# A change to a kernel

A Trainium2 kernel in Tile for eight cores. Each change is traced through the code before it is run; then its result is given, and at the end why.

## The inputs

From the reference program:

~~~python
kernel_name = 'mk_seq_postln_d1_jaxref_r8_3449e5'
~~~

The reference program's inputs, by name, type and shape, before any split over the cores:

~~~text
L0_attn_x: bfloat16 [2, 1024, 256]
L0_attn_Wq: bfloat16 [256, 256]
L0_attn_Wk: bfloat16 [256, 64]
L0_attn_Wv: bfloat16 [256, 64]
L0_attn_Wo: bfloat16 [256, 256]
L0_ffn_router_w: bfloat16 [8, 256]
L0_ffn_gate_up_proj: bfloat16 [8, 256, 1024]
L0_ffn_down_proj: bfloat16 [8, 512, 256]
L0_ffn_shared_gate_w: bfloat16 [256, 512]
L0_ffn_shared_up_w: bfloat16 [256, 512]
L0_ffn_shared_down_w: bfloat16 [512, 256]
~~~

## The kernel

This version passes the check below.

~~~python
import numpy as np
import concourse.bass as bass
import concourse.tile as tile
from concourse import mybir
BF = mybir.dt.bfloat16
F32 = mybir.dt.float32
U32 = mybir.dt.uint32
OP = mybir.AluOpType
AF = mybir.ActivationFunctionType
AX = mybir.AxisListType
ET = mybir.EngineType
SLOPES = [2.0 ** (-0.5 * (i + 1)) for i in range(4)]
NBLK = [2, 2, 3, 3]
STEPS = [(0, 0), (1, 0), (2, 0), (3, 0), (0, 1), (1, 1), (2, 1), (3, 1), (2, 2), (3, 2)]
CAP = 64
def input_shard_spec():
    return {"L0_attn_x": ("core_a", None, None)}
def _consts():
    c = np.zeros((8, 128, 16), np.float32)
    p = np.arange(128, dtype=np.float64)
    for i, (g, d) in enumerate(STEPS):
        c[:, :, i] = (SLOPES[g] * (p - 64 - 128 * d)).astype(np.float32)
    c[:, :, 10] = (np.arange(8) % 4 != 0).astype(np.float32)[:, None]
    c[:, :, 11] = 1e-5
    return c
def kernel(tc, ins, outs):
    nc = tc.nc
    x = ins["L0_attn_x"]
    out = outs[0]
    V, S, G, T = nc.vector, nc.scalar, nc.gpsimd, nc.tensor
    cdram = nc.inline_tensor(_consts(), name="kconst")
    with tc.sbuf_pool(name="sb", bufs=1) as P, tc.sbuf_pool(name="wk", bufs=3) as W, tc.psum_pool(
        name="pss", bufs=2
    ) as PS, tc.psum_pool(name="pso", bufs=2) as PO, tc.psum_pool(name="psm", bufs=2) as PM, tc.manual_schedule(
        engines={ET.PE, ET.Activation, ET.DVE, ET.Pool, ET.SP}
    ):
        wq = P.tile([128, 2, 256], BF, name="wq")
        wk = P.tile([128, 2, 64], BF, name="wk")
        wv = P.tile([128, 2, 64], BF, name="wv")
        wo = P.tile([128, 2, 256], BF, name="wo")
        rw = P.tile([8, 256], BF, name="rw")
        sgw = P.tile([128, 2, 512], BF, name="sgw")
        suw = P.tile([128, 2, 512], BF, name="suw")
        sdw = P.tile([128, 4, 256], BF, name="sdw")
        gu = P.tile([128, 8, 2, 1024], BF, name="gu")
        dn = P.tile([128, 8, 4, 256], BF, name="dn")
        xo = P.tile([128, 2, 256], BF, name="xo")
        xh = P.tile([128, 2, 256], BF, name="xh")
        cst = P.tile([128, 16], F32, name="cst")
        kn = lambda ap: ap.rearrange("(n p) d -> p n d", p=128)
        nc.scalar.dma_start(out=wq[:], in_=kn(ins["L0_attn_Wq"]))
        nc.scalar.dma_start(out=wk[:], in_=kn(ins["L0_attn_Wk"]))
        nc.scalar.dma_start(out=wv[:], in_=kn(ins["L0_attn_Wv"]))
        S.preload_act_table_set("natural_log_exp_and_others")
        pid_sp = nc.sync.partition_id()
        r_sp = nc.sync.snap(pid_sp % 4)
        nc.sync.dma_start(out=xo[:], in_=kn(x[0, bass.ds(r_sp * 256, 256), :]))
        nc.sync.dma_start(out=xh[:], in_=kn(x[0, bass.ds(((r_sp + 3) % 4) * 256, 256), :]))
        nc.sync.dma_start(out=cst[:], in_=cdram[bass.ds(pid_sp, 1)].rearrange("o p f -> (o p) f"))
        nc.sync.dma_start(out=wo[:], in_=kn(ins["L0_attn_Wo"]))
        nc.sync.dma_start(out=rw[:], in_=ins["L0_ffn_router_w"][:, :])
        nc.sync.dma_start(out=sgw[:], in_=kn(ins["L0_ffn_shared_gate_w"]))
        nc.sync.dma_start(out=suw[:], in_=kn(ins["L0_ffn_shared_up_w"]))
        nc.sync.dma_start(out=sdw[:], in_=kn(ins["L0_ffn_shared_down_w"]))
        for e in range(8):
            nc.sync.dma_start(out=gu[:, e], in_=kn(ins["L0_ffn_gate_up_proj"][e]))
            nc.sync.dma_start(out=dn[:, e], in_=kn(ins["L0_ffn_down_proj"][e]))
        ident = P.tile([128, 128], BF, name="ident")
        tri = P.tile([128, 128], BF, name="tri")
        upx = P.tile([128, 128], BF, name="upx")
        onesb = P.tile([128, 128], BF, name="onesb")
        G.memset(onesb[:], 1.0)
        G.affine_select(out=ident[:], in_=onesb[:], pattern=[[-1, 128]], compare_op=OP.is_equal, fill=0.0, base=0, channel_multiplier=1)
        G.affine_select(out=tri[:], in_=onesb[:], pattern=[[1, 128]], compare_op=OP.is_ge, fill=0.0, base=0, channel_multiplier=-1)
        G.affine_select(out=upx[:], in_=onesb[:], pattern=[[1, 128]], compare_op=OP.is_gt, fill=0.0, base=0, channel_multiplier=-1)
        io512 = P.tile([128, 512], BF, name="io512")
        G.iota(io512[:], pattern=[[1, 512]], base=-256, channel_multiplier=0, allow_small_or_imprecise_dtypes=True)
        eoff = P.tile([128, 16], BF, name="eoff")
        G.iota(eoff[:], pattern=[[0, 2], [CAP, 8]], base=-256, channel_multiplier=0, allow_small_or_imprecise_dtypes=True)
        junk = P.tile([128, 512], BF, name="junk")
        wqp = P.tile([128, 2, 2, 4, 4, 32], BF, name="wqp")
        wkp = P.tile([128, 2, 2, 4, 32], BF, name="wkp")
        wva = P.tile([128, 2, 4, 17], BF, name="wva")
        xT = P.tile([128, 2, 512], BF, name="xT")
        V.memset(junk[:].bitcast(U32), 0)
        V.memset(wqp[:].rearrange("p l k j g d -> p (l k j g d)").bitcast(U32), 0)
        V.memset(wkp[:].rearrange("p l k g d -> p (l k g d)").bitcast(U32), 0)
        V.memset(wva[:], 0.0)
        def warm(n, w=512):
            jp = PM.tile([128, 512], F32, name="jp", tag="m")
            for _ in range(n):
                T.matmul(jp[:, 0:w], onesb[:], junk[:, 0:w], start=True, stop=True)
        warm(6)
        for k in range(2):
            wqv = wq[:, k, :].rearrange("p (g j d) -> p j g d", g=4, j=4)
            V.tensor_copy(wqp[:, 0, k, :, :, 0:16], wqv)
            V.tensor_copy(wqp[:, 1, k, :, 2:4, 0:16], wqv[:, :, 0:2])
            V.tensor_copy(wqp[:, 1, k, :, 0:2, 0:16], wqv[:, :, 2:4])
        wkv = wk[:].rearrange("p k (g d) -> p k g d", g=4)
        V.tensor_copy(wkp[:, 0, :, :, 0:16], wkv)
        V.tensor_copy(wkp[:, 1, :, 2:4, 0:16], wkv[:, :, 0:2])
        V.tensor_copy(wkp[:, 1, :, 0:2, 0:16], wkv[:, :, 2:4])
        V.tensor_copy(wva[:, :, :, 0:16], wv[:].rearrange("p k (g d) -> p k g d", g=4))
        for i, xx in enumerate((xo, xh)):
            tp = PO.tile([128, 2, 256], BF, name="tp", tag="o")
            for h in range(2):
                for n in range(2):
                    T.transpose(tp[:, h, n * 128 : n * 128 + 128], xx[:, n, h * 128 : h * 128 + 128], ident[:])
            (V.tensor_copy if i == 0 else S.copy)(xT[:, :, 256 - 256 * i : 512 - 256 * i], tp[:])
        kT = [P.tile([128, 384], BF, name=f"kT{t}") for t in range(2)]
        qT = [P.tile([128, 4, 128], BF, name=f"qT{t}") for t in range(2)]
        warm(1)
        for t in range(2):
            qps = PS.tile([128, 4, 128], F32, name="qps", tag="s")
            for j in range(4):
                for k in range(2):
                    T.matmul(qps[:, j, :], wqp[:, t, k, j].rearrange("p g d -> p (g d)"), xT[:, k, 256 + 128 * t : 384 + 128 * t], start=k == 0, stop=k == 1)
            (V.tensor_copy if t == 0 else S.copy)(qT[t][:], qps[:])
        for t in range(2):
            kps = PM.tile([128, 384], F32, name="kps", tag="m")
            for k in range(2):
                T.matmul(kps[:], wkp[:, t, k].rearrange("p g d -> p (g d)"), xT[:, k, 128 * t : 384 + 128 * t], start=k == 0, stop=k == 1)
            (V.tensor_copy if t == 0 else S.copy)(kT[t][:], kps[:])
        vps = PM.tile([128, 4, 4, 17], F32, name="vps", tag="m")
        va = P.tile([128, 4, 4, 17], BF, name="va")
        def v_proj():
            for b in range(4):
                for k in range(2):
                    T.matmul(vps[:, b].rearrange("p g d -> p (g d)"), xT[:, k, 128 * b : 128 * b + 128], wva[:, k].rearrange("p g d -> p (g d)"), start=k == 0, stop=k == 1)
            V.tensor_scalar(va[:, 0:2], vps[:, 0:2], cst[:, 10:11], None, OP.mult)
            V.tensor_copy(va[:, 2:4], vps[:, 2:4])
            V.tensor_copy(va[:, 0:2, :, 16:17], cst[:, 10:11, None, None].to_broadcast([128, 2, 4, 1]))
            V.memset(va[:, 2:4, :, 16:17], 1.0)
        o = [PO.tile([128, 16, 17], F32, name=f"o{t}", tag="o") for t in range(2)]
        first = [True, True]
        pts = {}
        def s_step(i):
            gi, d = STEPS[i]
            s = PS.tile([128, 2, 512], F32, name="s", tag="s")
            for t in range(2):
                st = 32 * ((gi + 2 * t) % 4)
                T.matmul(s[:, t, :], kT[t][st : st + 16, (2 - d) * 128 : (3 - d) * 128], qT[t][st : st + 16, :, :], start=True, stop=True)
            pt = W.tile([128, 2, 4, 128], BF, name="pt")
            S.activation(pt[:].rearrange("p t j q -> p (t j q)"), s[:].rearrange("p t c -> p (t c)"), AF.Exp, bias=cst[:, i : i + 1], scale=0.25)
            pts[i] = pt
        def mask(i):
            if STEPS[i][1] == 0:
                pv = pts[i][:].rearrange("p t j q -> p (t j) q")
                V.tensor_tensor(pv, pv, tri[:, None, :].to_broadcast([128, 8, 128]), OP.mult)
        def av_step(i):
            gi, d = STEPS[i]
            for t in range(2):
                for j in range(4):
                    T.matmul(o[t][:, 4 * gi + j, :], pts[i][:, t, j, :], va[:, 2 + t - d, gi, :], start=first[t], stop=i == 9, skip_group_check=True)
                    first[t] = False
        s_step(0)
        s_step(1)
        v_proj()
        rwT = P.tile([128, 2, 8], BF, name="rwT")
        rwc = P.tile([128, 2, 8], F32, name="rwc")
        rwp = P.tile([128, 2, 2, 8], BF, name="rwp")
        rtp = PM.tile([128, 2, 8], BF, name="rtp", tag="m")
        for k in range(2):
            T.transpose(rtp[:, k, :], rw[:, k * 128 : k * 128 + 128], ident[0:8, 0:8])
        V.tensor_copy(rwT[:], rtp[:])
        swp = PM.tile([128, 8], F32, name="swp", tag="m")
        for k in range(2):
            T.matmul(swp[:], onesb[:], rwT[:, k, :], start=k == 0, stop=k == 1)
        for k in range(2):
            V.scalar_tensor_tensor(rwc[:, k, :], swp[:], -1.0 / 256.0, rwT[:, k, :], OP.mult, OP.add)
        G.tensor_copy(rwp[:, 0], rwc[:])
        G.tensor_tensor(rwp[:, 1], rwc[:], rwp[:, 0], OP.subtract)
        for i in range(2, 10):
            mask(i - 2)
            s_step(i)
            av_step(i - 2)
            if i > 4:
                warm(1)
        mask(8)
        av_step(8)
        av_step(9)
        warm(2)
        yps = [PS.tile([128, 256], F32, name=f"yps{t}", tag="s") for t in range(2)]
        rhi = P.tile([128, 2, 2, 128], BF, name="rhi")
        rlo = P.tile([128, 2, 2, 128], BF, name="rlo")
        onT = []
        recs = []
        for t in range(2):
            rec = W.tile([128, 16], F32, name="rec")
            V.reciprocal(rec[:], o[t][:, :, 16])
            recs.append(rec)
        for t in range(2):
            on = W.tile([128, 16, 16], BF, name="on")
            V.tensor_tensor(on[:], o[t][:, :, 0:16], recs[t][:, :, None].to_broadcast([128, 16, 16]), OP.mult)
            otp = PM.tile([128, 2, 128], BF, name="otp", tag="m")
            onf = on[:].rearrange("p h d -> p (h d)")
            for k in range(2):
                T.transpose(otp[:, k, :], onf[:, k * 128 : k * 128 + 128], ident[:])
            oT = W.tile([128, 2, 128], BF, name="oT")
            S.copy(oT[:], otp[:])
            onT.append(oT)
        lg = PM.tile([128, 2, 8], F32, name="lg", tag="m")
        rTs = []
        for t in range(2):
            rT = PO.tile([128, 2, 128], F32, name="rT", tag="o")
            for h in range(2):
                T.matmul(rT[:, h, :], ident[:], xT[:, h, 256 + 128 * t : 384 + 128 * t], start=True, stop=False)
                for k in range(2):
                    T.matmul(rT[:, h, :], wo[:, k, h * 128 : h * 128 + 128], onT[t][:, k, :], start=False, stop=k == 1)
            S.copy(rhi[:, t], rT[:])
            V.tensor_tensor(rlo[:, t], rT[:], rhi[:, t], OP.subtract)
        for t in range(2):
            T.matmul(yps[t][:], ident[:], xo[:, t, :], start=True, stop=False)
            for k in range(2):
                T.matmul(yps[t][:], onT[t][:, k, :], wo[:, k, :], start=False, stop=k == 1)
        st = P.tile([128, 2, V.BN_STATS_DIM], F32, name="st")
        mv = P.tile([128, 2, V.BN_AGGR_DIM], F32, name="mv")
        rs = P.tile([128, 2], F32, name="rs")
        nb = P.tile([128, 2], F32, name="nb")
        mx = P.tile([128, 2, 1], F32, name="mx")
        oh = P.tile([128, 2, 8], BF, name="oh")
        for t in range(2):
            for n, (src, wi) in enumerate(((rhi, 0), (rhi, 1), (rlo, 0))):
                for k in range(2):
                    T.matmul(lg[:, t, :], src[:, t, k, :], rwp[:, wi, k, :], start=n + k == 0, stop=n + k == 3)
        warm(1)
        V.bn_stats(st[:, 0, :], yps[0][:])
        V.tensor_reduce(mx[:], lg[:], AX.X, OP.max)
        V.tensor_tensor(oh[:], lg[:], mx[:].to_broadcast([128, 2, 8]), OP.is_ge)
        pre = PM.tile([128, 2, 8], F32, name="pre", tag="m")
        pf = pre[:].rearrange("p t e -> p (t e)")
        T.matmul(pf, onesb[0:1, :], eoff[0:1, :], start=True, stop=False)
        T.matmul(pre[:, 1, :], onesb[:], oh[:, 0, :], start=False, stop=False, skip_group_check=True)
        T.matmul(pf, upx[:], oh[:].rearrange("p t e -> p (t e)"), start=False, stop=True)
        V.bn_stats(st[:, 1, :], yps[1][:])
        for t in range(2):
            V.bn_aggr(mv[:, t, :], st[:, t, :])
        S.activation(rs[:], mv[:, :, 1], AF.Ln, bias=cst[:, 11:12])
        S.activation(rs[:], rs[:], AF.Exp, scale=-0.5)
        pos = P.tile([128, 2], F32, name="pos")
        pj = P.tile([128, 2, 8], F32, name="pj")
        pm = P.tile([128, 2, 512], BF, name="pm")
        for t in range(2):
            V.scalar_tensor_tensor(pj[:, t, :], pre[:, t, :], 1.0, oh[:, t, :], OP.mult, OP.mult, accum_out=pos[:, t : t + 1])
        V.scalar_tensor_tensor(nb[:], mv[:, :, 0], -1.0, rs[:], OP.mult, OP.mult)
        mlg = P.tile([128, 2], F32, name="mlg")
        V.tensor_tensor(mlg[:], mx[:, :, 0], rs[:], OP.mult)
        x1b = P.tile([128, 2, 256], BF, name="x1b")
        for t in range(2):
            S.activation(x1b[:, t, :], yps[t][:], AF.Identity, bias=nb[:, t : t + 1], scale=rs[:, t : t + 1])
        th = P.tile([128, 2], F32, name="th")
        S.activation(th[:], mlg[:], AF.Exp, scale=-1.0)
        S.preload_act_table_set("silu_and_others")
        V.tensor_scalar(pm[:, 0, :], io512[:], pos[:, 0:1], None, OP.is_equal)
        V.tensor_scalar(pm[:, 1, :], io512[:], pos[:, 1:2], None, OP.is_equal)
        warm(2)
        xtp = PM.tile([128, 2, 256], BF, name="xtp", tag="m")
        for t in range(2):
            for k in range(2):
                T.transpose(xtp[:, k, t * 128 : t * 128 + 128], x1b[:, t, k * 128 : k * 128 + 128], ident[:])
        x1T = P.tile([128, 2, 256], BF, name="x1T")
        V.tensor_scalar(th[:], th[:], 1.0, None, OP.add)
        V.reciprocal(th[:], th[:])
        x1s = P.tile([128, 2, 256], BF, name="x1s")
        for t in range(2):
            V.tensor_scalar(x1s[:, t, :], x1b[:, t, :], th[:, t : t + 1], None, OP.mult)
        V.tensor_copy(x1T[:], xtp[:])
        gps = PS.tile([128, 4, 256], F32, name="gps", tag="s")
        ups = PS.tile([128, 4, 256], F32, name="ups", tag="s")
        sg = P.tile([128, 4, 256], BF, name="sg")
        sa = P.tile([128, 4, 256], BF, name="sa")
        xs = P.tile([128, 2, 512], BF, name="xs")
        ops = [PO.tile([128, 256], F32, name=f"ops{t}", tag="o") for t in range(2)]
        def shared(w, ps):
            for f in range(4):
                for k in range(2):
                    T.matmul(ps[:, f, :], w[:, k, f * 128 : f * 128 + 128], x1T[:, k, :], start=k == 0, stop=k == 1)
        xps = [PM.tile([128, 512], F32, name=f"xps{k}", tag="m") for k in range(2)]
        for k in range(2):
            for t in range(2):
                T.matmul(xps[k][:], x1s[:, t, k * 128 : k * 128 + 128], pm[:, t, :], start=t == 0, stop=t == 1)
        S.copy(xs[:, 0, :], xps[0][:])
        V.tensor_copy(xs[:, 1, :], xps[1][:])
        pmT = P.tile([128, 4, 256], BF, name="pmT")
        ptp = PM.tile([128, 4, 256], BF, name="ptp", tag="m")
        shared(sgw, gps)
        S.activation(sg[:], gps[:], AF.Silu)
        shared(suw, ups)
        for c in range(4):
            for t in range(2):
                T.transpose(ptp[:, c, t * 128 : t * 128 + 128], pm[:, t, c * 128 : c * 128 + 128], ident[:])
        ys = P.tile([128, 4, 256], BF, name="ys")
        eas = {}
        def gu_step(pr):
            gp = PS.tile([128, 2, 2, 256], F32, name="gp", tag="s")
            for el in range(2):
                e = 2 * pr + el
                for c in range(8):
                    for k in range(2):
                        T.matmul(
                            gp[:, el, c // 4, (c % 4) * CAP : (c % 4 + 1) * CAP],
                            gu[:, e, k, c * 128 : c * 128 + 128],
                            xs[:, k, e * CAP : e * CAP + CAP],
                            start=k == 0,
                            stop=k == 1,
                        )
            eg = W.tile([128, 2, 256], BF, name="eg")
            ea = W.tile([128, 2, 256], BF, name="ea")
            S.activation(eg[:], gp[:, :, 0, :], AF.Silu)
            V.tensor_tensor(ea[:], gp[:, :, 1, :], eg[:], OP.mult)
            eas[pr] = ea
        def dn_step(pr):
            yp = PM.tile([128, 256], F32, name="yp", tag="m")
            for f in range(4):
                for el in range(2):
                    T.matmul(yp[el * 64 : el * 64 + 64, :], eas[pr][:, el, f * CAP : f * CAP + CAP], dn[:, 2 * pr + el, f, :], start=f == 0, stop=f == 3, skip_group_check=True)
            S.copy(ys[:, pr, :], yp[:])
        def comb(c, t):
            T.matmul(ops[t][:], pmT[:, c, t * 128 : t * 128 + 128], ys[:, c, :], start=False, stop=c == 3, skip_group_check=True)
        V.tensor_tensor(sa[:], ups[:], sg[:], OP.mult)
        gu_step(0)
        S.copy(pmT[:], ptp[:])
        gu_step(1)
        for t in range(2):
            T.matmul(ops[t][:], ident[:], x1b[:, t, :], start=True, stop=False, skip_group_check=True)
            for f in range(4):
                T.matmul(ops[t][:], sa[:, f, t * 128 : t * 128 + 128], sdw[:, f, :], start=False, stop=False, skip_group_check=True)
        dn_step(0)
        gu_step(2)
        dn_step(1)
        gu_step(3)
        S.preload_act_table_set("natural_log_exp_and_others")
        dn_step(2)
        for c in range(2):
            for t in range(2):
                comb(c, t)
        dn_step(3)
        for t in range(2):
            comb(2, t)
        for t in range(2):
            comb(3, t)
        x2 = [P.tile([128, 256], BF, name=f"x2{t}") for t in range(2)]
        ev = [P.tile([128, 8, 256], BF, name=f"ev{t}") for t in range(2)]
        ov = out[:].flatten_outer_dims().rearrange("(r n p) d -> n p r d", r=8, p=128)
        st2 = P.tile([128, 2, V.BN_STATS_DIM], F32, name="st2")
        mv2 = P.tile([128, 2, V.BN_AGGR_DIM], F32, name="mv2")
        rs2 = P.tile([128, 2], F32, name="rs2")
        for t in range(2):
            V.bn_stats(st2[:, t, :], ops[t][:])
            V.bn_aggr(mv2[:, t, :], st2[:, t, :])
            S.activation(rs2[:, t : t + 1], mv2[:, t, 1:2], AF.Ln, bias=cst[:, 11:12])
            S.activation(rs2[:, t : t + 1], rs2[:, t : t + 1], AF.Exp, scale=-0.5)
        V.tensor_scalar(x2[0][:], ops[0][:], mv2[:, 0, 0:1], rs2[:, 0:1], OP.subtract, OP.mult)
        nb2 = P.tile([128, 1], F32, name="nb2")
        G.tensor_scalar(nb2[:], mv2[:, 1, 0:1], -1.0, rs2[:, 1:2], OP.mult, OP.mult)
        S.activation(x2[1][:], ops[1][:], AF.Identity, bias=nb2[:], scale=rs2[:, 1:2])
        with tc.collective(replica_groups=[list(range(8))], shared_outs=[ev[0][:], ev[1][:]], sems=2) as cc:
            for t in range(2):
                cc.remote_dma_broadcast_einops(ev[t][:], x2[t][:], remote_sem=cc.sems[t], repeat="R p f -> S p R f")
            for t in range(2):
                cc.wait_inc(cc.sems[t], 16, acquire=[ev[t][:]])
                nc.sync.dma_start(out=ov[t], in_=ev[t][:])
~~~

## The check

Each version is built for the chip and then run in the instruction-level simulator with its race detector on. The run must end, and the outputs must be finite and agree with the reference within bounds. A version can fail by a data race, a semaphore race, a deadlock, NaN or inf, wrong values, a read of memory that it has not written, or a refusal by the build. The simulator fills memory that was never written with NaN and refuses most reads of bytes that still belong to an earlier tile. Tile gives a tile its slot at its first write; tiles of one tag take their slots in the order in which the code first writes them, while other ready work may be reordered; a deadlock over slots is found when the kernel is built. The race detector takes semaphore waits and drains, with what follows from them, as order. Queue order serves between TensorE's matmuls and transposes, except in the row-tile case below; on another engine it does not order a compute instruction's write after an earlier compute instruction's read, whatever the distance. It also counts as data races, when nothing orders them, two engines on one PSUM bank and 32-partition quadrant, reads included; two matmuls from different row tiles of one tiling mode into one bank and quadrant; and two Pool instructions in which different Q7 cores both read or both write the same 16 partitions, the cores being counted from each operand's start partition. A wait on an engine's compute instruction covers its earlier compute instructions. Most reads of SBUF or PSUM bytes last written under another tensor's name are refused, padding included.

## Change 1, to the kernel above

~~~diff
--- before.py
+++ after.py
@@ -1,3 +1,4 @@
+from contextlib import ExitStack
 import numpy as np
 import concourse.bass as bass
 import concourse.tile as tile
@@ -13,15 +14,20 @@
 NBLK = [2, 2, 3, 3]
 STEPS = [(0, 0), (1, 0), (2, 0), (3, 0), (0, 1), (1, 1), (2, 1), (3, 1), (2, 2), (3, 2)]
 CAP = 64
+QK2 = 6300.0
 def input_shard_spec():
     return {"L0_attn_x": ("core_a", None, None)}
 def _consts():
-    c = np.zeros((8, 128, 16), np.float32)
+    c = np.zeros((8, 128, 32), np.float32)
     p = np.arange(128, dtype=np.float64)
     for i, (g, d) in enumerate(STEPS):
         c[:, :, i] = (SLOPES[g] * (p - 64 - 128 * d)).astype(np.float32)
     c[:, :, 10] = (np.arange(8) % 4 != 0).astype(np.float32)[:, None]
     c[:, :, 11] = 1e-5
+    for s in range(4):
+        c[:, 32 * s : 32 * s + 32, 12 + s] = 1.0
+    c[:, :, 16] = 256.0 * (np.arange(8) % 4)[:, None] + p
+    c[:, :, 17:25] = 8.0 - np.arange(8)
     return c
 def kernel(tc, ins, outs):
     nc = tc.nc
@@ -46,7 +52,7 @@
         dn = P.tile([128, 8, 4, 256], BF, name="dn")
         xo = P.tile([128, 2, 256], BF, name="xo")
         xh = P.tile([128, 2, 256], BF, name="xh")
-        cst = P.tile([128, 16], F32, name="cst")
+        cst = P.tile([128, 32], F32, name="cst")
         kn = lambda ap: ap.rearrange("(n p) d -> p n d", p=128)
         nc.scalar.dma_start(out=wq[:], in_=kn(ins["L0_attn_Wq"]))
         nc.scalar.dma_start(out=wk[:], in_=kn(ins["L0_attn_Wk"]))
@@ -65,6 +71,10 @@
         for e in range(8):
             nc.sync.dma_start(out=gu[:, e], in_=kn(ins["L0_ffn_gate_up_proj"][e]))
             nc.sync.dma_start(out=dn[:, e], in_=kn(ins["L0_ffn_down_proj"][e]))
+        stack = ExitStack()
+        ev = [P.tile([128, 8, 256], BF, name=f"ev{t}") for t in range(2)]
+        kall = P.tile([1, 8, 1], F32, name="kall")
+        cc = stack.enter_context(tc.collective(replica_groups=[list(range(8))], shared_outs=[ev[0][:], ev[1][:], kall[:]], sems=3))
         ident = P.tile([128, 128], BF, name="ident")
         tri = P.tile([128, 128], BF, name="tri")
         upx = P.tile([128, 128], BF, name="upx")
@@ -156,6 +166,14 @@
         s_step(0)
         s_step(1)
         v_proj()
+        strips = P.tile([128, 4], BF, name="strips")
+        sqq = P.tile([128, 2, 512], BF, name="sqq")
+        sqk = P.tile([128, 2, 128], BF, name="sqk")
+        G.tensor_copy(strips[:], cst[:, 12:16])
+        for t in range(2):
+            qf = qT[t][:].rearrange("p j q -> p (j q)")
+            G.tensor_tensor(sqq[:, t, :], qf, qf, OP.mult)
+            G.tensor_tensor(sqk[:, t, :], kT[t][:, 256:384], kT[t][:, 256:384], OP.mult)
         rwT = P.tile([128, 2, 8], BF, name="rwT")
         rwc = P.tile([128, 2, 8], F32, name="rwc")
         rwp = P.tile([128, 2, 2, 8], BF, name="rwp")
@@ -174,12 +192,15 @@
             mask(i - 2)
             s_step(i)
             av_step(i - 2)
-            if i > 4:
-                warm(1)
         mask(8)
         av_step(8)
         av_step(9)
-        warm(2)
+        nps = PS.tile([128, 10, 4], F32, name="nps", tag="s")
+        for t in range(2):
+            for j in range(4):
+                T.matmul(nps[:, 4 * t + j, :], sqq[:, t, j * 128 : j * 128 + 128], strips[:], start=True, stop=True)
+            T.matmul(nps[:, 8 + t, :], sqk[:, t, :], strips[:], start=True, stop=True)
+        warm(1)
         yps = [PS.tile([128, 256], F32, name=f"yps{t}", tag="s") for t in range(2)]
         rhi = P.tile([128, 2, 2, 128], BF, name="rhi")
         rlo = P.tile([128, 2, 2, 128], BF, name="rlo")
@@ -199,6 +220,9 @@
             oT = W.tile([128, 2, 128], BF, name="oT")
             S.copy(oT[:], otp[:])
             onT.append(oT)
+        gm = P.tile([128, 2], BF, name="gm")
+        V.tensor_reduce(gm[:, 0:1], nps[:, 0:8, :], AX.XY, OP.max)
+        V.tensor_reduce(gm[:, 1:2], nps[:, 8:10, :], AX.XY, OP.max)
         lg = PM.tile([128, 2, 8], F32, name="lg", tag="m")
         rTs = []
         for t in range(2):
@@ -253,7 +277,12 @@
         S.preload_act_table_set("silu_and_others")
         V.tensor_scalar(pm[:, 0, :], io512[:], pos[:, 0:1], None, OP.is_equal)
         V.tensor_scalar(pm[:, 1, :], io512[:], pos[:, 1:2], None, OP.is_equal)
-        warm(2)
+        gtp = PO.tile([1, 512], F32, name="gtp", tag="o")
+        for i in range(2):
+            T.matmul(gtp[:, i * 128 : i * 128 + 128], gm[:, i : i + 1], ident[:], start=True, stop=True)
+        for t in range(2):
+            T.matmul(gtp[:, 256:264], onesb[:, 0:1], oh[:, t, :], start=t == 0, stop=t == 1)
+        warm(1)
         xtp = PM.tile([128, 2, 256], BF, name="xtp", tag="m")
         for t in range(2):
             for k in range(2):
@@ -265,6 +294,21 @@
         for t in range(2):
             V.tensor_scalar(x1s[:, t, :], x1b[:, t, :], th[:, t : t + 1], None, OP.mult)
         V.tensor_copy(x1T[:], xtp[:])
+        chk = P.tile([1, 4], F32, name="chk")
+        kmx = P.tile([1, 1], F32, name="kmx")
+        V.tensor_reduce(kmx[:], gtp[:, 128:256], AX.X, OP.max)
+        V.tensor_reduce(chk[:, 0:1], gtp[:, 0:128], AX.X, OP.max)
+        V.tensor_reduce(chk[:, 2:3], gtp[:, 256:264], AX.X, OP.max)
+        V.tensor_reduce(chk[:, 3:4], gtp[:, 256:264], AX.X, OP.add)
+        cc.remote_dma_broadcast_einops(kall[:], kmx[:], remote_sem=cc.sems[2], repeat="R p f -> S p R f")
+        cc.wait_inc(cc.sems[2], 16, acquire=[kall[:]])
+        km = P.tile([1, 8], F32, name="km")
+        oki = P.tile([1, 1], mybir.dt.int32, name="oki")
+        G.tensor_scalar(km[:], kall[:, :, 0], chk[:, 0:1], QK2, OP.mult, OP.is_le)
+        for n in (4, 2, 1):
+            G.tensor_tensor(km[:, 0:n], km[:, 0:n], km[:, n : 2 * n], OP.mult)
+        G.tensor_scalar(chk[:, 2:3], chk[:, 2:3], float(CAP), km[:, 0:1], OP.is_le, OP.mult)
+        G.tensor_scalar(oki[:], chk[:, 3:4], 256.0, chk[:, 2:3], OP.is_equal, OP.mult)
         gps = PS.tile([128, 4, 256], F32, name="gps", tag="s")
         ups = PS.tile([128, 4, 256], F32, name="ups", tag="s")
         sg = P.tile([128, 4, 256], BF, name="sg")
@@ -339,24 +383,163 @@
             comb(2, t)
         for t in range(2):
             comb(3, t)
+        okv = nc.values_load(oki[:], min_val=0, max_val=1)
+        def slow():
+            xf = P.tile([128, 8, 256], BF, name="xf")
+            xTf = P.tile([128, 2, 1024], BF, name="xTf")
+            vf = P.tile([128, 8, 64], BF, name="vf")
+            nc.sync.dma_start(out=xf[:], in_=kn(x[0]))
+            for n in range(8):
+                tp = PM.tile([128, 2, 128], BF, name="tpf", tag="m")
+                for k in range(2):
+                    T.transpose(tp[:, k, :], xf[:, n, k * 128 : k * 128 + 128], ident[:])
+                V.tensor_copy(xTf[:, :, n * 128 : n * 128 + 128], tp[:])
+            kTf = [P.tile([128, 1024], BF, name=f"kTf{t}") for t in range(2)]
+            for t in range(2):
+                for c in range(2):
+                    kp = PM.tile([128, 512], F32, name="kpf", tag="m")
+                    for k in range(2):
+                        T.matmul(kp[:], wkp[:, t, k].rearrange("p g d -> p (g d)"), xTf[:, k, 512 * c : 512 * c + 512], start=k == 0, stop=k == 1)
+                    V.tensor_copy(kTf[t][:, 512 * c : 512 * c + 512], kp[:])
+            for n in range(8):
+                vp = PM.tile([128, 64], F32, name="vpf", tag="m")
+                for k in range(2):
+                    T.matmul(vp[:], xTf[:, k, n * 128 : n * 128 + 128], wv[:, k, :], start=k == 0, stop=k == 1)
+                V.tensor_copy(vf[:, n, :], vp[:])
+            rel = P.tile([128, 1024], F32, name="rel")
+            cm = P.tile([128, 1024], F32, name="cm")
+            bias = P.tile([128, 1024], F32, name="bias")
+            onf = P.tile([128, 2, 256], BF, name="onf")
+            S.preload_act_table_set("natural_log_exp_and_others")
+            for t in range(2):
+                G.iota(rel[:], pattern=[[1, 1024]], base=-128 * t, channel_multiplier=0, allow_small_or_imprecise_dtypes=True)
+                V.tensor_scalar(rel[:], rel[:], cst[:, 16:17], None, OP.subtract)
+                V.tensor_scalar(cm[:], rel[:], 0.0, -1e30, OP.is_gt, OP.mult)
+                for g in range(4):
+                    V.scalar_tensor_tensor(bias[:], rel[:], SLOPES[g], cm[:], OP.mult, OP.add)
+                    sp = 32 * ((g + 2 * t) % 4)
+                    for j in range(4):
+                        s = PS.tile([128, 1024], F32, name="sf", tag="s")
+                        for c in range(2):
+                            T.matmul(s[:, 512 * c : 512 * c + 512], qT[t][sp : sp + 16, j, :], kTf[t][sp : sp + 16, 512 * c : 512 * c + 512], start=True, stop=True)
+                        z = W.tile([128, 1024], F32, name="z")
+                        m = W.tile([128, 1], F32, name="m")
+                        l = W.tile([128, 1], F32, name="l")
+                        pe = W.tile([128, 1024], BF, name="pe")
+                        pT = W.tile([128, 8, 128], BF, name="pT")
+                        V.scalar_tensor_tensor(z[:], s[:], 0.25, bias[:], OP.mult, OP.add)
+                        V.tensor_reduce(m[:], z[:], AX.X, OP.max)
+                        V.tensor_scalar(m[:], m[:], -1.0, None, OP.mult)
+                        S.activation(pe[:], z[:], AF.Exp, bias=m[:], accum_out=l[:])
+                        pp = PM.tile([128, 8, 128], BF, name="pp", tag="m")
+                        for n in range(8):
+                            T.transpose(pp[:, n, :], pe[:, n * 128 : n * 128 + 128], ident[:])
+                        S.copy(pT[:], pp[:])
+                        oo = PO.tile([128, 16], F32, name="oo", tag="o")
+                        for n in range(8):
+                            T.matmul(oo[:], pT[:, n, :], vf[:, n, 16 * g : 16 * g + 16], start=n == 0, stop=n == 7)
+                        V.reciprocal(l[:], l[:])
+                        V.tensor_scalar(onf[:, t, 64 * g + 16 * j : 64 * g + 16 * j + 16], oo[:], l[:], None, OP.mult)
+            yf = [PS.tile([128, 256], F32, name=f"yf{t}", tag="s") for t in range(2)]
+            ah = W.tile([128, 2, 128], BF, name="ah")
+            al = W.tile([128, 2, 128], BF, name="al")
+            oT = W.tile([128, 2, 128], BF, name="oTf")
+            lf = P.tile([128, 2, 8], F32, name="lf")
+            for t in range(2):
+                otp = PM.tile([128, 2, 128], BF, name="otf", tag="m")
+                for k in range(2):
+                    T.transpose(otp[:, k, :], onf[:, t, k * 128 : k * 128 + 128], ident[:])
+                V.tensor_copy(oT[:], otp[:])
+                rT = PO.tile([128, 2, 128], F32, name="rTf", tag="o")
+                for h in range(2):
+                    T.matmul(rT[:, h, :], ident[:], xT[:, h, 256 + 128 * t : 384 + 128 * t], start=True, stop=False)
+                    for k in range(2):
+                        T.matmul(rT[:, h, :], wo[:, k, h * 128 : h * 128 + 128], oT[:, k, :], start=False, stop=k == 1)
+                V.tensor_copy(ah[:], rT[:])
+                V.tensor_tensor(al[:], rT[:], ah[:], OP.subtract)
+                T.matmul(yf[t][:], ident[:], xo[:, t, :], start=True, stop=False)
+                for k in range(2):
+                    T.matmul(yf[t][:], oT[:, k, :], wo[:, k, :], start=False, stop=k == 1)
+                lp = PM.tile([128, 8], F32, name="lp", tag="m")
+                for n, (src, wi) in enumerate(((ah, 0), (ah, 1), (al, 0))):
+                    for k in range(2):
+                        T.matmul(lp[:], src[:, k, :], rwp[:, wi, k, :], start=n + k == 0, stop=n + k == 3)
+                V.tensor_copy(lf[:, t, :], lp[:])
+            m8 = P.tile([128, 2, 1], F32, name="m8")
+            w8 = P.tile([128, 2, 8], F32, name="w8")
+            x1f = P.tile([128, 2, 256], BF, name="x1f")
+            x1fT = P.tile([128, 2, 256], BF, name="x1fT")
+            V.tensor_reduce(mx[:], lf[:], AX.X, OP.max)
+            V.tensor_tensor(w8[:], lf[:], mx[:].to_broadcast([128, 2, 8]), OP.is_ge)
+            V.tensor_tensor(w8[:], w8[:], cst[:, None, 17:25].to_broadcast([128, 2, 8]), OP.mult)
+            V.tensor_reduce(m8[:], w8[:], AX.X, OP.max)
+            V.tensor_tensor(w8[:], w8[:], m8[:].to_broadcast([128, 2, 8]), OP.is_equal)
+            for t in range(2):
+                V.bn_stats(st[:, t, :], yf[t][:])
+                V.bn_aggr(mv[:, t, :], st[:, t, :])
+            S.activation(rs[:], mv[:, :, 1], AF.Ln, bias=cst[:, 11:12])
+            S.activation(rs[:], rs[:], AF.Exp, scale=-0.5)
+            V.tensor_tensor(mlg[:], mx[:, :, 0], rs[:], OP.mult)
+            S.activation(th[:], mlg[:], AF.Exp, scale=-1.0)
+            V.tensor_scalar(th[:], th[:], 1.0, None, OP.add)
+            V.reciprocal(th[:], th[:])
+            xp = PM.tile([128, 2, 256], BF, name="xpf", tag="m")
+            for t in range(2):
+                V.tensor_scalar(x1f[:, t, :], yf[t][:], mv[:, t, 0:1], rs[:, t : t + 1], OP.subtract, OP.mult)
+                V.tensor_scalar(w8[:, t, :], w8[:, t, :], th[:, t : t + 1], None, OP.mult)
+                for k in range(2):
+                    T.transpose(xp[:, k, t * 128 : t * 128 + 128], x1f[:, t, k * 128 : k * 128 + 128], ident[:])
+            V.tensor_copy(x1fT[:], xp[:])
+            S.preload_act_table_set("silu_and_others")
+            for t in range(2):
+                T.matmul(ops[t][:], ident[:], x1f[:, t, :], start=True, stop=False, skip_group_check=True)
+            for e in range(-1, 8):
+                if e < 0:
+                    xe = x1fT
+                else:
+                    xn = W.tile([128, 2, 256], BF, name="xn")
+                    xe = W.tile([128, 2, 256], BF, name="xe")
+                    xq = PM.tile([128, 2, 256], BF, name="xq", tag="m")
+                    for t in range(2):
+                        V.tensor_scalar(xn[:, t, :], x1f[:, t, :], w8[:, t, e : e + 1], None, OP.mult)
+                        for k in range(2):
+                            T.transpose(xq[:, k, t * 128 : t * 128 + 128], xn[:, t, k * 128 : k * 128 + 128], ident[:])
+                    V.tensor_copy(xe[:], xq[:])
+                for f in range(4):
+                    hp = PS.tile([128, 2, 256], F32, name="hp", tag="s")
+                    for u in range(2):
+                        for k in range(2):
+                            w = (sgw, suw)[u][:, k, f * 128 : f * 128 + 128] if e < 0 else gu[:, e, k, 512 * u + 128 * f : 512 * u + 128 * f + 128]
+                            T.matmul(hp[:, u, :], w, xe[:, k, :], start=k == 0, stop=k == 1)
+                    hg = W.tile([128, 256], BF, name="hg")
+                    ha = W.tile([128, 256], BF, name="ha")
+                    S.activation(hg[:], hp[:, 0, :], AF.Silu)
+                    V.tensor_tensor(ha[:], hp[:, 1, :], hg[:], OP.mult)
+                    for t in range(2):
+                        T.matmul(ops[t][:], ha[:, t * 128 : t * 128 + 128], sdw[:, f, :] if e < 0 else dn[:, e, f, :], start=False, stop=e == 7 and f == 3, skip_group_check=True)
+            S.preload_act_table_set("natural_log_exp_and_others")
         x2 = [P.tile([128, 256], BF, name=f"x2{t}") for t in range(2)]
-        ev = [P.tile([128, 8, 256], BF, name=f"ev{t}") for t in range(2)]
         ov = out[:].flatten_outer_dims().rearrange("(r n p) d -> n p r d", r=8, p=128)
         st2 = P.tile([128, 2, V.BN_STATS_DIM], F32, name="st2")
         mv2 = P.tile([128, 2, V.BN_AGGR_DIM], F32, name="mv2")
         rs2 = P.tile([128, 2], F32, name="rs2")
-        for t in range(2):
-            V.bn_stats(st2[:, t, :], ops[t][:])
-            V.bn_aggr(mv2[:, t, :], st2[:, t, :])
-            S.activation(rs2[:, t : t + 1], mv2[:, t, 1:2], AF.Ln, bias=cst[:, 11:12])
-            S.activation(rs2[:, t : t + 1], rs2[:, t : t + 1], AF.Exp, scale=-0.5)
-        V.tensor_scalar(x2[0][:], ops[0][:], mv2[:, 0, 0:1], rs2[:, 0:1], OP.subtract, OP.mult)
         nb2 = P.tile([128, 1], F32, name="nb2")
-        G.tensor_scalar(nb2[:], mv2[:, 1, 0:1], -1.0, rs2[:, 1:2], OP.mult, OP.mult)
-        S.activation(x2[1][:], ops[1][:], AF.Identity, bias=nb2[:], scale=rs2[:, 1:2])
-        with tc.collective(replica_groups=[list(range(8))], shared_outs=[ev[0][:], ev[1][:]], sems=2) as cc:
-            for t in range(2):
-                cc.remote_dma_broadcast_einops(ev[t][:], x2[t][:], remote_sem=cc.sems[t], repeat="R p f -> S p R f")
-            for t in range(2):
-                cc.wait_inc(cc.sems[t], 16, acquire=[ev[t][:]])
-                nc.sync.dma_start(out=ov[t], in_=ev[t][:])
+        def ln2():
+            for t in range(2):
+                V.bn_stats(st2[:, t, :], ops[t][:])
+                V.bn_aggr(mv2[:, t, :], st2[:, t, :])
+                S.activation(rs2[:, t : t + 1], mv2[:, t, 1:2], AF.Ln, bias=cst[:, 11:12])
+                S.activation(rs2[:, t : t + 1], rs2[:, t : t + 1], AF.Exp, scale=-0.5)
+            V.scalar_tensor_tensor(nb2[:], mv2[:, 1, 0:1], -1.0, rs2[:, 1:2], OP.mult, OP.mult)
+            S.activation(x2[1][:], ops[1][:], AF.Identity, bias=nb2[:], scale=rs2[:, 1:2])
+            V.tensor_scalar(x2[0][:], ops[0][:], mv2[:, 0, 0:1], rs2[:, 0:1], OP.subtract, OP.mult)
+        ln2()
+        with tc.If(okv == 0):
+            slow()
+            ln2()
+        for t in range(2):
+            cc.remote_dma_broadcast_einops(ev[t][:], x2[t][:], remote_sem=cc.sems[t], repeat="R p f -> S p R f")
+        for t in range(2):
+            cc.wait_inc(cc.sems[t], 16, acquire=[ev[t][:]])
+            nc.sync.dma_start(out=ov[t], in_=ev[t][:])
+        stack.close()
~~~

### Trace

1. The diff, hunk by hunk.
 - Import of `ExitStack`; `QK2 = 6300.0`; constants widened from 16 to 32 columns: 12..15 strip indicators, 16 row index, 17..24 descending weights.
 - `cst` becomes `[128, 32]` F32.
 - `ev` moves up; new `kall` `[1, 8, 1]`; the collective is opened early with `sems=3`.
 - New `strips`, `sqq`, `sqk`, written on Pool.
 - Some `warm` calls go; new `nps`, pool PS, tag "s".
 - New `gm` `[128, 2]` BF, two max reduces from `nps`.
 - New `gtp`, pool PO, tag "o".
 - `chk`, `kmx`, a remote broadcast of `kmx` on `cc.sems[2]`, a wait, then `km` and `oki` on Pool.
 - `values_load` of `oki`; a function `slow()` with tiles in P, W, PS ("s"), PO ("o") and PM ("m"); `ln2()` run once, then `slow()` and `ln2()` under `tc.If(okv == 0)`; the final broadcasts reuse the early `cc`.

2. Constants. Does the wider `cst` stay defined? `c = np.zeros((8, 128, 32), np.float32)` fills every column, and the DMA writes `cst[:]` whole. Columns 17:25 take an 8-vector and column 16 an (8,1)+(128,) sum of shape (8,128). Closed by the shapes.

3. Norms. `sqq` is 2 x 512, filled per `t` from `qT[t]`; `sqk` from `kT[t][:, 256:384]`. Both sources were copied out of PSUM in full, so the padding rows inside the 32-strips hold results of zeroed weights, not NaN. Pool reads SBUF only here. `nps` is 10 x 4 fp32 = 160 bytes, one bank; ten groups, each a single start/stop matmul. A later `start` clears bits of the bank but not data, as the Trainium skill says of PSUM zero regions, and none of these groups accumulates afterwards. Closed.

4. Tag "s" round `nps`. With two slots, the order is `s`(8), `s`(9), `nps`, `yps0`, `yps1`, `gps`. `nps` takes the slot of `s`(8), `yps0` that of `s`(9), and `yps1` waits for `nps` to be read. Its readers are `V.tensor_reduce(gm[:, 0:1], ...)` and the next line. They come on VectorE after the reads of `o` and before the `rlo` subtractions. The matmuls into `yps1` come on PE after `rT`, which needs only `oT`. Does `gm` wait on PE work later than `yps1`? It needs only the `nps` matmuls, which are earlier. Closed. `gm` is bf16, but the operation is a maximum, not a sum; the add reduce, `chk[:, 3:4]`, goes to F32.

5. `gtp`. `[1, 512]` F32 is one full bank. Tag "o" takes, in order: `tp`, `tp`, `o0`, `o1`, `rT`, `rT`, `gtp`, `ops0`, `ops1`. `gtp` takes the slot of the first `rT`, `ops0` that of the second, and `ops1` waits for the four reduces from `gtp`. Those stand on VectorE after `V.tensor_copy(x1T[:], xtp[:])`, whose PE input precedes any `ops` matmul. The columns 0:128, 128:256 and 256:264 are all written before they are read; the count group in 256:264 starts and then accumulates with no other start between. Closed.

6. The flag exchange. `kmx` is written on VectorE before it is sent; `kall` is acquired by `cc.wait_inc(cc.sems[2], 16, acquire=[kall[:]])` before Pool reads it. Each core contributes one element, and the count 16 agrees with the count used for the same eight-core broadcast of `x2`. Each of the three semaphores is used for one broadcast. The product tree over 4, 2, 1 reads `km[:, n : 2 * n]` and writes `km[:, 0:n]`, which are disjoint. `oki` ends as 0 or 1. All on one partition, hence one Q7 core. Closed on the printed lines.

7. SBUF growth. `slow()` adds about 4096 (`xf`) + 4096 (`xTf`) + 1024 + 4096 (`kTf`) + 12288 (`rel`, `cm`, `bias`) + 1024 in P, and three slots each of `z` 4096, `pe` 2048, `pT` 2048 in W, 24576 bytes, with several smaller tiles. The weights `gu` and `dn` are 49152 bytes, and the rest is tens of KiB. The total is below about 208 KiB. PSUM: PS 2 x 2 banks, PO 2 x 1, PM 2 x 1 = 8; `sf` is 4096 bytes = 2 banks, `pp` is 2048 bytes. Closed.

8. Tag "o" inside `slow()`. PO has `bufs=2`. The holders on entry are `ops = [PO.tile([128, 256], F32, name=f"ops{t}", tag="o") for t in range(2)]`. Both were first written in the fast path by `T.matmul(ops[t][:], ident[:], x1b[:, t, :], start=True, ...)`, so both slots are theirs. When does a release of `ops` come? It depends on all accessors. After the first `ln2()` reads them, `slow()` writes the same two tiles again: `T.matmul(ops[t][:], ident[:], x1f[:, t, :], start=True, ...)`, then accumulates over e = -1..7, and the second `ln2()` reads them. So neither is free until the end of the If body.

9. Who wants a slot in between? First trip, t=0, g=0, j=0: `oo = PO.tile([128, 16], F32, name="oo", tag="o")`, first written by `T.matmul(oo[:], pT[:, n, :], ...)`. It needs a third slot under tag "o". Could one of `ops` be given up first? The later `ops[t]` matmul takes `x1f`, which comes from `yf`, from `oT`, from `onf`, which is written by reading `oo`. So `ops` cannot be finished until `oo` has been written, and `oo` cannot be written until an `ops` is released. The same holds for `rTf`, also tag "o", and for all 32 `oo` tiles.

10. Could the conditional rescue this? The If body is scheduled at build as a unit whether or not `okv` is 0 at run time, so its instructions need slots on every input. `start=True` on `ops` does not make a new tile: the same objects are named. The cycle therefore stands before any data is seen.

11. Other tags in `slow()`. `sf` under "s" comes after `gp`, whose readers are done; `yf0`, `yf1` hold "s" until the `x1f` lines, and `hp` comes only later. Under "m", `tpf`, `kpf`, `vpf`, `pp`, `otf`, `lp`, `xpf`, `xq` are short-lived. No second cycle there.

12. Weighing. The exchange, the norms and the space close. The certain fault is the slot cycle between `oo` and the two live `ops` tiles under tag "o" with two buffers, met when the kernel is built. A refusal of some operand while the code is traced would come earlier, the bf16 output of the `gm` maximum being the nearest candidate, but no printed line supports it. The forecast is a deadlock found by the build.

Verdict before the run: it deadlocks (chance of passing: 3 in 100).

### Result

The version deadlocked.

~~~text
concourse.bass_interp.DeadlockException: Deadlock detected!
Tile oo_963 (needed by I-964, InstMatmult from kernel.py::440) is waiting for a slot of tag 'o' of pool 'pso' (bufs=2); all of that tag's slots are held by ops0_567, ops1_568.
If the tiles on a line above must be live at the same time, raise bufs= for their tag or give some of them another tag.
Core 0, ins I-965, InstMatmult from kernel.py::440 deadlocked waiting for instruction I-964, InstMatmult from kernel.py::440 to start in instruction I-965
Core 0, ins I-966, InstMatmult from kernel.py::440 deadlocked waiting for instruction I-965, InstMatmult from kernel.py::440 to start in instruction I-966
Core 0, ins I-973, InstTensorScalarPtr from kernel.py::442 deadlocked waiting for instruction I-971, InstMatmult from kernel.py::440 to complete in instruction I-973
Core 0, ins I-975, InstMatmult from kernel.py::424 deadlocked waiting for instruction I-971, InstMatmult from kernel.py::440 to start in instruction I-975
Core 0, ins I-976, InstMatmult from kernel.py::424 deadlocked waiting for instruction I-975, InstMatmult from concourse/kernels
~~~

## Trying a fix

Steps 8 and 9 already found this fault: oo_963, first written by matmul I-964, finds both slots of tag 'o' in pso (bufs=2) held by ops0_567 and ops1_568. Both oo and rTf, the same slip, need another tag; psm's "m" has only short-lived one-bank holders.

~~~diff
--- before.py
+++ after.py
@@ -436,5 +436,5 @@
                             T.transpose(pp[:, n, :], pe[:, n * 128 : n * 128 + 128], ident[:])
                         S.copy(pT[:], pp[:])
-                        oo = PO.tile([128, 16], F32, name="oo", tag="o")
+                        oo = PM.tile([128, 16], F32, name="oo", tag="m")
                         for n in range(8):
                             T.matmul(oo[:], pT[:, n, :], vf[:, n, 16 * g : 16 * g + 16], start=n == 0, stop=n == 7)
@@ -451,5 +451,5 @@
                     T.transpose(otp[:, k, :], onf[:, t, k * 128 : k * 128 + 128], ident[:])
                 V.tensor_copy(oT[:], otp[:])
-                rT = PO.tile([128, 2, 128], F32, name="rTf", tag="o")
+                rT = PM.tile([128, 2, 128], F32, name="rTf", tag="m")
                 for h in range(2):
                     T.matmul(rT[:, h, :], ident[:], xT[:, h, 256 + 128 * t : 384 + 128 * t], start=True, stop=False)
~~~

No tile inside slow() asks for tag "o" any more. Under "m", pp is read by S.copy before the oo matmuls need pT, and otf, rTf and lp are each read without waiting for a later "m" tile, so two slots suffice. Both moved tiles fit one bank; PSUM stays at eight. What remains open is what the deadlock may have hidden: the flag load, the conditional inside the open collective, and the one-element broadcast. Chance of passing: 70 in 100.

The patched version passed the check.

The run confirms that moving both `oo` and `rTf` to tag "m" removes the slot cycle, and that the flag load, the conditional and the one-element broadcast pass the check. The patch cures the fault. Both tiles now share the two slots of tag "m" with the other "m" tiles of `slow()`, among them `pp`, `otf` and `lp`. The `rTf` hunk was not tested alone, the result does not say whether `slow()` ran, and the patched version was not run on a chip.

## Why change 1 failed

The rule is Tile's release by accessors: a slot is free only after the last use of its tile, and a write with `start=True` to the same tile object is one more use, not a new tile. Before the change no "o" tile was first written between the uses of `ops`, so two slots were enough.

On a chip. The build stops while the instructions are being ordered, so no program exists and nothing reaches a chip.

The trace in hindsight. The forecast was right. Steps 8 and 9 decided it, and they hold: both slots of tag "o" held by `ops`, `oo` as a third claimant, and `x1f` depending on `oo`. The recount gives 2 x 4 x 4 = 32 `oo` tiles and 4 + 2 + 2 = 8 PSUM banks.

The norm tile (10 x 4 fp32, 160 bytes) and the W slots in step 7, 3 x 8192 = 24576 bytes, also recount correctly.

Step 12's doubt about a refusal of the bf16 output of `gm` is settled: the patched version keeps that line and passes. Step 6's exchange closes too, since the patched version keeps it unchanged.

To carry over. When a fallback path reuses tiles of the main path, list the tiles of the same tag first written between the two uses, and check whether the later use depends on them, by data or by an engine's queue order, while all `bufs` slots are held.
